# A change to a kernel

A Trainium2 kernel in Tile for eight cores. Each change is traced through the code before it is run; then its result is given, and at the end why.

## The inputs

From the reference program:

~~~python
kernel_name = 'mk_vit_tower_d1_tok_img1024_r4_765c38'
~~~

The reference program's inputs, by name, type and shape, before any split over the cores:

~~~text
x: bfloat16 [16, 3, 96, 96]
L0_tok_W: bfloat16 [256, 768]
L0_tok_b: bfloat16 [256]
L0_tok_class_token: bfloat16 [1, 1, 256]
L0_tok_pos_embedding: bfloat16 [1, 37, 256]
L0_attn_Wq: bfloat16 [256, 1024]
L0_attn_bq: bfloat16 [1024]
L0_attn_Wk: bfloat16 [256, 1024]
L0_attn_bk: bfloat16 [1024]
L0_attn_Wv: bfloat16 [256, 1024]
L0_attn_bv: bfloat16 [1024]
L0_attn_Wo: bfloat16 [1024, 256]
L0_attn_bo: bfloat16 [256]
L0_ffn_router_w: bfloat16 [256, 8]
L0_ffn_router_b: bfloat16 [8]
L0_ffn_w1: bfloat16 [8, 256, 1024]
L0_ffn_b1: bfloat16 [8, 1024]
L0_ffn_w2: bfloat16 [8, 1024, 256]
L0_ffn_b2: bfloat16 [8, 256]
~~~

## The kernel

This version passes the check below.

~~~python
from contextlib import ExitStack
import numpy as np
import ml_dtypes
import concourse.bass as bass
from concourse import mybir
from concourse.masks import make_identity
BF = mybir.dt.bfloat16
F32 = mybir.dt.float32
AF = mybir.ActivationFunctionType
ALU = mybir.AluOpType
AX = mybir.AxisListType
ET = mybir.EngineType
ALL = ("core_a", "core_b", "hbm")
GROUPS = [list(range(8))]
T = 74
N = 37
CAP = 93
BIG = 512.0
PW = (48, 56, 56, 56, 40)
PO = tuple(slice(sum(PW[:k]), sum(PW[:k + 1])) for k in range(len(PW)))
C_SEL, C_TRI, C_IOTA, C_NI = 0, 128, 202, 298
C_END = 384
BANK = {2: 2, 0: 3, 4: 4, 1: 5, 3: 6, 5: 7}
def input_shard_spec():
    return {
        "x": (ALL, None, None, None),
        "L0_ffn_w1": (ALL, None, None),
        "L0_ffn_b1": (ALL, None),
        "L0_ffn_w2": (ALL, None, None),
        "L0_ffn_b2": (ALL, None),
    }
def _consts():
    c = np.zeros((128, C_END), np.float32)
    for n in range(T):
        i = n % N
        c[i, C_SEL + n] = 1.0
        c[37 if i == 0 else 38, C_SEL + n] = 1.0
    a = np.arange(T)
    c[:T, C_TRI:C_TRI + T] = (a[:, None] < a[None, :]) - BIG * np.eye(T)
    c[:, C_IOTA:C_IOTA + CAP] = np.arange(CAP)[None, :]
    for j in range(N):
        c[j, C_NI + j] = -1.0
        c[64 + j, C_NI + N + j] = -1.0
    return c.astype(ml_dtypes.bfloat16)
def kernel(tc, ins, outs):
    nc = tc.nc
    ins = {k: v[tuple(slice(None) for _ in v.shape)] for k, v in ins.items()}
    out = outs[0][:, :, :]
    consts = nc.inline_tensor(_consts(), name="cst")
    with (
        tc.sbuf_pool(name="sb", bufs=1) as sb,
        tc.psum_pool(name="pp", bufs=1) as pp,
        nc.allow_low_precision(reason="bf16 operands"),
        tc.manual_schedule(engines={ET.PE, ET.Activation, ET.DVE, ET.Pool, ET.SP}),
    ):
        _body(tc, nc, ins, out, consts, sb, pp)
def _body(tc, nc, ins, out, consts, sb, pp):
    starters = {}
    keep = []
    def st(shape, dt, name):
        return sb.tile(shape, dt, name=name)
    def bank(slot, name, shape=(128, 512), dt=F32):
        keep.append(pp.tile(list(shape), dt, name=name, offset=2048 * BANK[slot], bufs=1))
        return keep[-1]
    def pair(slot, name):
        keep.append(pp.tile([128, 2, 512], F32, name=name, offset=2048 * BANK[slot], bufs=1))
        return keep[-1]
    def mm(o, lhsT, rhs, key):
        p0 = o.base_partition()
        q = tuple(range(p0 // 32, (p0 + o.shape[0] - 1) // 32 + 1))
        d = starters.setdefault(key if isinstance(key, str) else id(key), {})
        first = [x for x in q if x in d]
        assert len(first) in (0, len(q))
        nc.tensor.matmul(o, lhsT, rhs, start=not first, stop=True, skip_group_check=True)
        for x in q:
            d[x] = True
    xs = st([72, 768], BF, "xs")
    xr = st([72, 6, 128], BF, "xr")
    wn = st([128, 2, 768], BF, "wn")
    cst = st([128, C_END], BF, "cst")
    pb = st([128, 256], BF, "pb")
    wq = st([128, 2, 1024], BF, "wq")
    wk = st([128, 2, 1024], BF, "wk")
    wv = st([128, 2, 1024], BF, "wv")
    wo = st([128, 8, 256], BF, "wo")
    w1 = st([128, 2, 1024], BF, "w1")
    w2 = st([128, 8, 256], BF, "w2")
    rw = st([128, 2, 8], BF, "rw")
    bk = st([128, 128], BF, "bk")
    bv = st([128, 1024], BF, "bv")
    bq = st([128, 1024], BF, "bq")
    b1 = st([128, 1024], BF, "b1")
    bs = st([128, 512], BF, "bs")
    rb = st([T, 8], BF, "rb")
    bo, b2 = bs[:, 0:256], bs[:, 256:512]
    def kxm(nm):
        a = ins[nm] if "attn" in nm else ins[nm][0]
        return a.rearrange("(c p) d -> p c d", p=128)
    nc.scalar.preload_act_table_set("natural_log_exp_and_others")
    nc.vector.memset(pb[:], 0.0)
    nc.sync.dma_start(out=xs[:], in_=ins["x"].rearrange("b c (g p) w -> (b c g) (p w)", p=8))
    nc.scalar.dma_start(out=wn[:, 0], in_=ins["L0_tok_W"][0:128, :])
    nc.sync.dma_start(out=wn[:, 1], in_=ins["L0_tok_W"][128:256, :])
    nc.scalar.dma_start(out=cst[:], in_=consts[:, :])
    nc.scalar.dma_start(out=rw[:], in_=ins["L0_ffn_router_w"].rearrange("(c p) d -> p c d", p=128))
    wos = st([128, 256], BF, "wos")
    identt = st([128, 128], BF, "ident")
    make_identity(nc, identt[:])
    nc.gpsimd.dma_start(out=pb[37:38, :], in_=ins["L0_tok_class_token"][0])
    nc.gpsimd.dma_start(out=pb[38:39, :], in_=ins["L0_tok_b"].unsqueeze(0))
    ident = identt[:]
    sel = cst[:, C_SEL:C_SEL + T]
    tri = cst[0:T, C_TRI:C_TRI + T]
    iota = cst[:, C_IOTA:C_IOTA + CAP]
    negI = [cst[b * 64:b * 64 + N, C_NI + b * N:C_NI + b * N + N] for b in range(2)]
    iota2 = st([T, CAP, 2], BF, "iota2")
    hT = st([128, 8, 128], BF, "hT")
    ones = st([128, 256], BF, "ones")
    nc.vector.memset(ones[:], 1.0)
    stt = {}
    for tag in "ab":
        stt[tag] = st([T, 5, 3], F32, "stt" + tag)
        nc.vector.memset(stt[tag][:, 4, 0:2], 0.0)
        nc.vector.memset(stt[tag][:, 4, 2:3], 256e-5)
    pT = st([128, 6, T], BF, "pT")
    nc.vector.memset(pT[:].rearrange("p k (b t) -> p k b t", b=2)[:, :, :, 0:1], 0.0)
    xnT = st([128, 2, 128], BF, "xnT")
    nc.vector.memset(xnT[:, :, N:64], 0.0)
    nc.vector.memset(bv[:], 0.0)
    nc.vector.memset(bk[:], 0.0)
    nc.vector.memset(bq[:], 0.0)
    fours = st([128, 64], BF, "fours")
    nc.vector.memset(fours[:], BIG / 128)
    c256 = st([128, 128], BF, "c256")
    nc.vector.memset(c256[:], 1.0 / 256)
    nc.vector.memset(bs[:], 0.0)
    pid = nc.vector.partition_id()
    def half(w, nm, hf):
        nc.sync.dma_start(out=w[:, :, hf * 512:hf * 512 + 512], in_=kxm(nm)[:, :, hf * 512:hf * 512 + 512])
    nc.sync.dma_start(out=pb[0:37, :], in_=ins["L0_tok_pos_embedding"][0])
    half(wk, "L0_attn_Wk", 0)
    half(wq, "L0_attn_Wq", 0)
    nc.gpsimd.dma_start(out=bv[0:1, :], in_=ins["L0_attn_bv"].unsqueeze(0))
    nc.gpsimd.dma_start(out=bq[0:1, :], in_=ins["L0_attn_bq"].unsqueeze(0))
    pidp = nc.gpsimd.partition_id()
    nc.gpsimd.dma_start(out=wos[:], in_=ins["L0_attn_Wo"][bass.ds(pidp * 128, 128), :])
    nc.sync.dma_start(out=bo[0:1, :], in_=ins["L0_attn_bo"].unsqueeze(0))
    nc.sync.dma_start(out=b2[0:1, :], in_=ins["L0_ffn_b2"])
    half(wk, "L0_attn_Wk", 1)
    half(wq, "L0_attn_Wq", 1)
    half(wv, "L0_attn_Wv", 0)
    half(wv, "L0_attn_Wv", 1)
    for w, nm, ends in ((wo, "L0_attn_Wo", (4, 8)), (w1, "L0_ffn_w1", (1, 2)), (w2, "L0_ffn_w2", (2, 4, 6, 8))):
        for lo, hi in zip((0,) + ends, ends):
            nc.sync.dma_start(out=w[:, lo:hi], in_=kxm(nm)[:, lo:hi])
    nc.gpsimd.dma_start(out=rb[0:T, :], in_=ins["L0_ffn_router_b"].unsqueeze(0).to_broadcast([T, 8]))
    wall = st([128, 8, 16], BF, "wall")
    NP = len(PW)
    xall = st([T, 8, 256], BF, "xall")
    mall = st([T, 8, 8], BF, "mall")
    oall = [st([CAP, 8, PW[k]], BF, f"oall{k}") for k in range(NP)]
    fall = st([T, 8, 256], BF, "fall")
    cm = tc.collective(replica_groups=GROUPS, shared_outs=[wall[:], mall[:], xall[:], fall[:]] + [o[:] for o in oall], sems=4 + NP)
    cc = cm.__enter__()
    sw, s0, s1, s2 = cc.sems[0:4]
    so = cc.sems[4:]
    def warm(o, n, cols=256):
        for _ in range(n):
            nc.tensor.matmul(o[:, 0:cols], ones[:, 0:128], ones[:, 0:cols], start=True, stop=True, skip_group_check=True)
    hps = [pp.tile([128, 512], F32, name=f"h{q}", offset=2048 * q, bufs=1) for q in range(2)]
    hx = [hps[q][0:T, 0:128] for q in range(2)]
    cols = [slice(0, 128), slice(128, 256)]
    warm(bank(5, "w0"), 8)
    for q in range(2):
        warm(hps[q], 1, 128)
    xrv = xr[:].rearrange("r w (p q) -> r w p q", p=8)
    xv = xs[:].rearrange("r (p w q) -> r w p q", p=8, w=6)
    nc.scalar.copy(xrv[:, 4:6], xv[:, 4:6])
    nc.scalar.dma_start(out=bk[0:8, :], in_=ins["L0_attn_bk"].rearrange("(c p) -> c p", p=128))
    for k in range(2):
        nc.vector.tensor_copy(xrv[:, 2 * k:2 * k + 2], xv[:, 2 * k:2 * k + 2])
    wT = st([128, 6, 256], BF, "wT")
    def wtrans(dh, hk):
        t = [bank((2, 4, 0, 2)[2 * dh + hk], f"wa{dh}{hk}", (128, 3, 64), BF), bank((3, 5, 1, 3)[2 * dh + hk], f"wb{dh}{hk}", (128, 3, 64), BF)]
        for kt in range(3):
            for r in range(2):
                for c in range(2):
                    k0 = (hk * 3 + kt) * 128 + c * 64
                    nc.tensor.transpose(t[r][c * 64:c * 64 + 64, kt, :], wn[r * 64:r * 64 + 64, dh, k0:k0 + 64], ident[r * 64:r * 64 + 64, r * 64:r * 64 + 64])
        for r in range(2):
            d0 = dh * 128 + r * 64
            (nc.scalar.copy, nc.vector.tensor_copy)[r](wT[:, 3 * hk:3 * hk + 3, d0:d0 + 64], t[r][:])
    xT = [bank(q, f"xT{q}", (128, 3, 72), BF) for q in range(2)]
    for gw in range(6):
        nc.tensor.transpose(xT[gw // 3][:, gw % 3, :], xr[:, gw, :], ident[0:72, 0:72])
    for q in range(2):
        for b in range(2):
            for half in range(2):
                o = pT[:].rearrange("p (c hf) t -> p c hf t", hf=2)[:, :, half, b * N + 1:b * N + 37].rearrange("p c (g w) -> p c g w", w=6)[:, :, :, q * 3:q * 3 + 3]
                i = xT[q][:].rearrange("p w (b c g h) -> p b h c g w", b=2, c=3, h=2)[:, b, half]
                (nc.vector.tensor_copy, nc.scalar.copy)[q](o, i)
    for dh in range(2):
        for hk in range(2):
            wtrans(dh, hk)
        nc.vector.memset(b1[:, dh * 512:dh * 512 + 512], 0.0)
    for q in range(2):
        for kt in range(6):
            mm(hx[q], pT[:, kt, :], wT[:, kt, cols[q]], hps[q])
        mm(hx[q], sel, pb[:, cols[q]], hps[q])
    def stats(tag, lv, mv):
        rs = st([T, 1], F32, "rs" + tag)
        for q in range(2):
            nc.vector.bn_stats(stt[tag][:, 2 * q:2 * q + 2].rearrange("p g s -> p (g s)"), hx[q])
        nc.vector.bn_aggr(mv, stt[tag][:])
        nc.scalar.activation(lv, mv[:, 1:2], AF.Ln)
        if tag == "a":
            nc.scalar.copy(biasT[:], btb[:, 0:16])
        nc.scalar.activation(rs[:], lv, AF.Exp, scale=-0.5)
        return rs
    q_ps = [bank(2, "q0"), bank(4, "q1")]
    v_ps = [bank(3, "v0"), bank(5, "v1")]
    biasT = st([128, 16], F32, "biasT")
    rwf = st([128, 2, 8], F32, "rwf")
    xm = st([T, 256], BF, "xm")
    xn = st([T, 256], BF, "xn")
    for hf in range(2):
        mm(v_ps[hf][0:101, :], ones[:, 0:101], bv[:, hf * 512:hf * 512 + 512], v_ps[hf])
    btb = bank(0, "btb")
    mm(btb[:, 0:8], bk[:], ident[:, 0:8], btb)
    for q in range(2):
        mm(btb[:, 8:16], c256[:], rw[:, q, :], btb)
    for q in range(2):
        mm(q_ps[q][:, 296:424], wos[:, cols[q]], ident, q_ps[q])
    for hf in range(2):
        for c4 in range(4):
            c = hf * 4 + c4
            mm(q_ps[hf][:, c4 * T:c4 * T + T], bq[:, c * 128:c * 128 + 128], ones[:, 0:T], q_ps[hf])
    wh = st([128, 2, 128 + T], BF, "wh")
    hbT = wh[:, :, 128:128 + T]
    mv = st([T, 2], F32, "mva")[:]
    rs = stats("a", bank(1, "lva")[0:T, 0:1], mv)
    rwc = st([128, 2, 2, 8], BF, "rwc")
    nc.gpsimd.tensor_tensor(rwf[:], rw[:], biasT[:, 8:16].unsqueeze(1).to_broadcast([128, 2, 8]), op=ALU.subtract)
    nc.gpsimd.tensor_copy(rwc[:, :, 0], rwf[:])
    nc.gpsimd.tensor_tensor(rwc[:, :, 1], rwf[:], rwc[:, :, 0], op=ALU.subtract)
    nc.gpsimd.dma_start(out=b1[0:1, :], in_=ins["L0_ffn_b1"])
    for q in range(2):
        nc.vector.tensor_scalar(xm[:, cols[q]], hx[q], mv[:, 0:1], None, op0=ALU.subtract)
    nc.vector.tensor_scalar(xn[:, cols[0]], xm[:, cols[0]], rs[:], None, op0=ALU.mult)
    nc.vector.tensor_scalar(xn[:, cols[1]], xm[:, cols[1]], rs[:], None, op0=ALU.mult)
    xo = xnT[:].rearrange("p q (b t) -> p q b t", b=2)[:, :, :, 0:N]
    for q in range(2):
        mm(q_ps[q][:, 424:424 + T], xm[:, cols[q]], ident[0:T, 0:T], q_ps[q])
        mm(q_ps[q][:, 424:424 + T], bo[:, cols[q]], ones[:, 0:T], q_ps[q])
    for q in range(2):
        tpq = bank(q, f"tp{q}", (128, T), BF)
        nc.tensor.transpose(tpq[:], xn[:, cols[q]], ident[0:T, 0:T])
        i = tpq[:].rearrange("p (b t) -> p b t", b=2)
        if q == 0:
            nc.scalar.copy(xo[:, q], i)
        else:
            nc.vector.tensor_copy(xo[:, q], i)
    for q in range(2):
        mm(hx[q], ones[:, 0:T], bo[:, cols[q]], hps[q])
    for q in range(2):
        nc.scalar.copy(wh[:, q], q_ps[q][:, 296:424 + T])
    wr_ps = hps[1][:, 496:512]
    wrl = st([128, 16], F32, "wrl")
    wrf = st([128, 8], F32, "wrf")
    wr = st([128, 2, 8], BF, "wr")
    HC = 4 * N
    qT = [st([128, 4 * T + 32], BF, f"qT{hf}") for hf in range(2)]
    for hf in range(2):
        nc.vector.memset(qT[hf][:, 4 * T:], 0.0)
    kT = [st([128, 4 * T], BF, f"kT{hf}") for hf in range(2)]
    v = st([128, 1024], BF, "v")
    aT = st([128, 8, T], BF, "aT")
    MW = (64, 37)
    pt = {}
    k_ps = [None, None]
    def qk(hf, which, lo=0, hi=4):
        w = (wq, wk)[which]
        if which == 1 and lo == 0:
            k_ps[hf] = bank(hf, f"k{hf}")
        ps = (q_ps, k_ps)[which][hf]
        for q in range(2):
            for c4 in range(lo, hi):
                c = hf * 4 + c4
                mm(ps[:, c4 * T:c4 * T + T], w[:, q, c * 128:c * 128 + 128], xo[:, q], ps)
        s = slice(hf * 4 + lo, hf * 4 + hi)
        sT = slice(lo * T, hi * T)
        i = ps[:, lo * T:hi * T]
        if which == 0:
            nc.scalar.copy(qT[hf][:, sT], i)
        else:
            nc.vector.tensor_tensor(kT[hf][:, sT].rearrange("p (c t) -> p c t", t=T), i.rearrange("p (c t) -> p c t", t=T), biasT[:, s].unsqueeze(2).to_broadcast([128, hi - lo, T]), op=ALU.add)
    def vmm(hf, q, eng=None):
        ps = v_ps[hf]
        s = slice(hf * 512, hf * 512 + 512)
        mm(ps[0:101, :], xnT[:, q, 0:101], wv[:, q, s], ps)
        if eng:
            eng(v[0:101, s], ps[0:101, :])
    S_ps = {}
    def scores(hf):
        S = S_ps[hf] = pair((2, 4)[hf], f"s{hf}")
        for which in range(2):
            for c4 in range(4):
                for b in range(2):
                    for par in range(2):
                        r0 = par * 64
                        g = b if which else b ^ par
                        l, r = (kT[hf], qT[hf]) if which else (qT[hf], kT[hf])
                        t0 = c4 * T + b * N
                        mm(S[g * 64:g * 64 + MW[g], par, which * 256 + c4 * N:which * 256 + c4 * N + N], l[r0:r0 + 64, t0:t0 + MW[g]], r[r0:r0 + 64, t0:t0 + N], f"s{hf}{par}")
    ms = {}
    def rowmax(hf):
        m = ms[hf] = st([128, 2, 4], BF, f"m{hf}")
        nc.vector.tensor_reduce(m[0:101], S_ps[hf][0:101, :, 0:HC].rearrange("p a (c j) -> p a c j", j=N), axis=AX.X, op=ALU.max)
    pt = {}
    def probs(hf):
        S = S_ps[hf]
        for c4 in range(4):
            for b in range(2):
                for par in range(2):
                    g = b ^ par
                    mm(S[b * 64:b * 64 + MW[b], par, 256 + c4 * N:256 + c4 * N + N], ms[hf][g * 64:g * 64 + N, par, c4:c4 + 1].to_broadcast([N, MW[b]]), negI[g], f"s{hf}{par}")
        p = pt[hf] = st([128, 2, HC], BF, f"p{hf}")
        nc.scalar.activation(p[0:101], S[0:101, :, 256:256 + HC], AF.Exp)
    o_ps = {}
    l_ps = {}
    ld = {}
    rd = {}
    def sums(hf):
        if hf:
            ld[0] = pair(4, "l1")
            l = l_ps[1] = [ld[0][:, b, 0:HC] for b in range(2)]
        else:
            l = l_ps[0] = [h[:, 128:128 + HC] for h in hps]
        for par in range(2):
            for b in range(2):
                nc.tensor.matmul(l[b][par * 64:par * 64 + 64], ones[b * 64:b * 64 + N, 0:64], pt[hf][b * 64:b * 64 + N, par], start=hf == 1, stop=True, skip_group_check=True)
    def log0(b):
        nc.scalar.activation(l_ps[0][b], l_ps[0][b], AF.Ln)
    def recip0():
        rd[0] = st([128, 2, HC], F32, "rd0")
        for b in range(2):
            nc.scalar.activation(rd[0][:, b], l_ps[0][b], AF.Exp, scale=-1.0)
    halves = [slice(0, HC // 2), slice(HC // 2, HC)]
    def recip1():
        l = ld[0]
        d = [st([128, 2, HC // 2], F32, f"ld{k}")[:] for k in range(2)]
        rd[1] = st([128, 2, HC], F32, "rd1")
        for k in range(2):
            nc.scalar.activation(d[k], l[:, :, halves[k]], AF.Ln)
        for k in range(2):
            nc.scalar.activation(rd[1][:, :, halves[k]], d[k], AF.Exp, scale=-1.0)
    def values(hf):
        o = o_ps[hf] = pair((2, 3)[hf], f"o{hf}")
        for c4 in range(4):
            for b in range(2):
                for par in range(2):
                    hd = (hf * 4 + c4) * 2 + par
                    mm(o[par * 64:par * 64 + 64, b, c4 * N:c4 * N + N], v[b * 64:b * 64 + N, hd * 64:hd * 64 + 64], pt[hf][b * 64:b * 64 + N, par, c4 * N:c4 * N + N], f"o{hf}{b}")
    def norm(hf):
        for s in halves:
            c = slice(hf * 4 + s.start // N, hf * 4 + s.stop // N)
            nc.vector.tensor_tensor(aT[:, c, :].rearrange("p c (b i) -> p b c i", b=2), o_ps[hf][:, :, s].rearrange("p b (c i) -> p b c i", i=N), rd[hf][:, :, s].rearrange("p b (c i) -> p b c i", i=N), op=ALU.mult)
    def vcopy(hf, lo=0, hi=512):
        nc.vector.tensor_copy(v[0:101, hf * 512 + lo:hf * 512 + hi], v_ps[hf][0:101, lo:hi])
    qk(0, 1)
    qk(0, 0)
    qk(1, 1)
    qk(1, 0)
    for q in range(2):
        nc.tensor.matmul(wr_ps, wh[:, q, 0:128], rwc[:, q].rearrange("p k e -> p (k e)"), start=False, stop=True, skip_group_check=True)
    nc.scalar.copy(wrl[:], wr_ps)
    nc.gpsimd.tensor_tensor(wrf[:], wrl[:, 0:8], wrl[:, 8:16], op=ALU.add)
    nc.gpsimd.tensor_copy(wr[:, 0], wrf[:])
    nc.gpsimd.tensor_tensor(wr[:, 1], wrf[:], wr[:, 0], op=ALU.subtract)
    scores(0)
    rowmax(0)
    vmm(0, 0)
    scores(1)
    rowmax(1)
    for k in range(2):
        s = slice(8 * k, 8 * k + 8)
        cc.remote_dma_broadcast_einops(wall[:, :, s], wr[:].rearrange("p k e -> p (k e)")[:, s], remote_sem=sw, repeat="R p f -> S p R f")
    probs(0)
    vmm(0, 1)
    vcopy(0)
    vmm(1, 0)
    sums(0)
    log0(0)
    probs(1)
    vmm(1, 1)
    vcopy(1)
    log0(1)
    recip0()
    values(0)
    sums(1)
    recip1()
    norm(0)
    values(1)
    def wo_rows(*qc):
        for q, cs in qc:
            for c in cs:
                mm(hx[q], aT[:, c, :], wo[:, c, cols[q]], hps[q])
    lg = bank(4, "lg")
    def wo_lg(cs):
        for k in range(2):
            for c in cs:
                mm(lg[0:T, 0:8], aT[:, c, :], wall[:, c, k * 8:k * 8 + 8], lg)
    wo_rows((0, (0, 1)), (1, (0, 1)))
    wo_rows((0, (2, 3)), (1, (2, 3)))
    norm(1)
    nc.vector.tensor_copy(iota2[:], iota[0:T].unsqueeze(2).to_broadcast([T, CAP, 2]))
    wo_rows((0, (4, 5)), (1, (4,)))
    wo_rows((0, (6, 7)), (1, (5, 6, 7)))
    for q in range(2):
        for k in range(2):
            mm(lg[0:T, 0:8], hbT[:, q, :], rwc[:, q, k, :], lg)
    cc.wait_inc(sw, 32, acquire=[wall[:]])
    wo_lg(range(8))
    xm2 = st([T, 128], BF, "xm2")
    mv = st([T, 2], F32, "mvb")[:]
    rs = stats("b", bank(5, "lvb")[0:T, 0:1], mv)
    nc.vector.tensor_scalar(xm2[:], hx[0], mv[:, 0:1], None, op0=ALU.subtract)
    lgt = st([T, 8], F32, "lgt")
    nc.vector.scalar_tensor_tensor(lgt[:], lg[0:T, 0:8], rs[:], rb[:], op0=ALU.mult, op1=ALU.add)
    nmr = st([T, 1], F32, "nmr")
    nc.vector.tensor_scalar(nmr[:], mv[:, 0:1], rs[:], -1.0, op0=ALU.mult, op1=ALU.mult)
    warm(bank(0, "wx"), 4)
    xb = st([T, 256], BF, "xb")
    XC = 84
    xc = [slice(0, XC), slice(XC, 256)]
    nc.scalar.activation(xb[:, 0:XC], xm2[:, 0:XC], AF.Copy, scale=rs[:])
    nc.scalar.activation(xb[:, 128:256], hx[1], AF.Identity, scale=rs[:], bias=nmr[:])
    m8 = st([T, 8], F32, "m8")
    nc.vector.max(m8[:], lgt[:])
    mask = st([T, 8], BF, "mask")
    nc.vector.tensor_scalar(mask[:], lgt[:], m8[:, 1:2], None, op0=ALU.is_ge)
    nc.vector.tensor_scalar(xb[:, XC:128], xm2[:, XC:128], rs[:], None, op0=ALU.mult)
    nm = st([T, 1], F32, "nm")
    nc.vector.tensor_scalar(nm[:], m8[:, 0:1], -1.0, None, op0=ALU.mult)
    ge = st([T, 8], F32, "ge")
    gs = st([T, 1], F32, "gs")
    nc.scalar.activation(ge[:], lgt[:], AF.Exp, bias=nm[:], accum_out=gs[:])
    nc.scalar.preload_act_table(AF.Gelu)
    gr = st([T, 1], F32, "gr")
    nc.vector.reciprocal(gr[:], gs[:])
    gw = st([T, 8], F32, "gw")
    nc.vector.tensor_scalar(gw[:], ge[:], gr[:], None, op0=ALU.mult)
    keys = [bank(0, "key0"), bank(2, "key1")]
    kvs = [k[0:T, 0:32] for k in keys]
    fs = [bank(4, "f0"), bank(5, "f1")]
    def fbias(c):
        f = fs[c // 2]
        mm(f[:, (c % 2) * CAP:(c % 2) * CAP + CAP], b1[:, c * 128:c * 128 + 128], ones[:, 0:CAP], f)
    for c in range(4):
        fbias(c)
    for q in range(2):
        mm(kvs[q], ones[:, 0:T], fours[:, 0:32], keys[q])
    hres = st([T, 256], F32, "hres")
    for q in range(2):
        nc.scalar.copy(hres[:, cols[q]], hx[q])
    eo = [hps[k][:, 320:320 + PW[k]] for k in range(2)]
    def eo_mm(k, lhsT, rhs):
        nc.tensor.matmul(eo[k], lhsT, rhs[:, PO[k]], start=False, stop=True, skip_group_check=True)
    warm(bank(1, "we"), 7)
    Sa = st([T, 3, CAP], BF, "Sa")
    Sd = st([T, 1, CAP], BF, "Sd")
    Sb = st([T, CAP, 2], BF, "Sb")
    Sc = [st([T, CAP], BF, f"Sc{k}") for k in range(2)]
    kb = st([T, 4], F32, "kb")
    kbh = st([T, 2], BF, "kbh")
    SoT = st([CAP, 8, 128], BF, "SoT")
    nc.gpsimd.memset(SoT[:, :, T:128], 0.0)
    nc.gpsimd.memset(hT[:, :, CAP:128], 0.0)
    kall = st([T, 64], F32, "kall")
    ko = st([T, 8], F32, "ko")
    k3 = [kv.rearrange("p (r e) -> p r e", e=8) for kv in kvs]
    def onehot(o, lo, n):
        kk = k3[0][:, lo:lo + n, bass.ds(pid, 1)].to_broadcast([T, n, CAP])
        nc.vector.tensor_tensor(o[:], iota[0:T].unsqueeze(1).to_broadcast([T, n, CAP]), kk, op=ALU.is_equal)
    with ExitStack() as stack:
        stack.push(cm)
        cc.remote_dma_broadcast_einops(xall[:, :, xc[0]], xb[:, xc[0]], remote_sem=s1, repeat="R p f -> S p R f")
        cc.remote_dma_broadcast_einops(mall[:], mask[:], remote_sem=s0, repeat="R p f -> S p R f")
        cc.remote_dma_broadcast_einops(xall[:, :, xc[1]], xb[:, xc[1]], remote_sem=s1, repeat="R p f -> S p R f")
        cc.wait_inc(s0, 16, acquire=[mall[:]])
        mf = mall[:].rearrange("p r e -> p (r e)")
        for q in range(2):
            mm(kvs[q], tri, mf[:, 32 * q:32 * q + 32], keys[q])
            for d in range(1, 4 + 4 * q):
                lo = max(d, 4 * q)
                mm(keys[q][0:T, 8 * lo - 32 * q:32], ones[0:T, 0:T], mf[:, 8 * (lo - d):8 * (4 + 4 * q - d)], keys[q])
        onehot(Sa, 0, 3)
        nc.vector.tensor_copy(kb[:].unsqueeze(2), k3[1][:, :, bass.ds(pid, 1)])
        nc.gpsimd.tensor_scalar(Sc[1][:], iota[0:T, :], kb[:, 3:4], None, op0=ALU.is_equal)
        nc.vector.tensor_copy(kbh[:].unsqueeze(2), k3[1][:, 0:2, bass.ds(pid, 1)])
        onehot(Sd, 3, 1)
        nc.vector.tensor_tensor(Sb[:], iota2[:], kbh[:].unsqueeze(1).to_broadcast([T, CAP, 2]), op=ALU.is_equal)
        nc.vector.tensor_scalar(Sc[0][:], iota[0:T, :], kb[:, 2:3], None, op0=ALU.is_equal)
        St = [Sa[:, 0], Sa[:, 1], Sa[:, 2], Sd[:, 0], Sb[:, :, 0], Sb[:, :, 1], Sc[0][:], Sc[1][:]]
        cc.wait_inc(s1, 32, acquire=[xall[:]])
        for q in range(2):
            nc.vector.tensor_copy(kall[:, 32 * q:32 * q + 32], kvs[q])
        nc.vector.tensor_copy(ko[:].unsqueeze(1), kall[:].rearrange("p (r e) -> p r e", e=8)[:, bass.ds(pid, 1), :])
        warm(bank(3, "wf"), 1)
        xg = [bank(3, "xg0"), bank(1, "xg1")]
        for r in range(8):
            for dc in range(2):
                mm(xg[dc][:, 0:CAP], xall[:, r, dc * 128:dc * 128 + 128], St[r], xg[dc])
        fs += [bank(0, "f2"), bank(2, "f3")]
        for c in range(4, 8):
            fbias(c)
        for k in range(2):
            eo_mm(k, ones[:, 0:128], b2)
        xgT = st([128, 2, CAP], BF, "xgT")
        nc.vector.tensor_copy(xgT[:, 0, :], xg[0][:, 0:CAP])
        nc.scalar.copy(xgT[:, 1, :], xg[1][:, 0:CAP])
        eok = [bank(3, "eo2"), bank(1, "eo3"), bank(4, "eo4")]
        eo += [e[:, 0:PW[2 + k]] for k, e in enumerate(eok)]
        for c2 in range(4):
            f = fs[c2]
            for q in range(2):
                for j in range(2):
                    c = c2 * 2 + j
                    mm(f[:, j * CAP:j * CAP + CAP], w1[:, q, c * 128:c * 128 + 128], xgT[:, q, :], f)
            if c2 == 3:
                for k in range(3):
                    mm(eo[2 + k], ones[:, 0:128], b2[:, PO[2 + k]], eok[k])
            nc.scalar.activation(hT[:, c2 * 2:c2 * 2 + 2, 0:CAP], f[:, 0:2 * CAP].rearrange("p (c t) -> p c t", c=2), AF.Gelu)
        So = st([T, 8, CAP], BF, "So")
        for e in range(8):
            nc.vector.tensor_scalar(So[:, e, :], iota[0:T, :], ko[:, e:e + 1], gw[:, e:e + 1], op0=ALU.is_equal, op1=ALU.mult)
        sp = [bank((0, 5)[k], f"sot{k}", (128, 4, T), BF) for k in range(2)]
        eb = st([CAP, 256], BF, "eb")
        def out_pieces(kjs):
            for k, j in kjs:
                for c in (2 * j, 2 * j + 1):
                    eo_mm(k, hT[:, c, :], w2[:, c, :])
                if j == 3:
                    (nc.scalar.copy, nc.vector.tensor_copy)[k % 2](eb[:, PO[k]], eo[k][0:CAP])
        out_pieces(((0, 0), (1, 0), (2, 0), (3, 0), (4, 0), (0, 1), (1, 1), (0, 2), (1, 2), (0, 3), (1, 3), (2, 1), (2, 2), (2, 3), (3, 1), (3, 2), (3, 3)))
        for e in range(8):
            nc.tensor.transpose(sp[e // 4][0:CAP, e % 4, :], So[:, e, :], ident[0:T, 0:T])
        for k, cp in enumerate((nc.scalar.copy, nc.vector.tensor_copy)):
            cp(SoT[:, 4 * k:4 * k + 4, 0:T], sp[k][0:CAP])
        out_pieces(((4, 1), (4, 2), (4, 3)))
        for n in range(NP):
            cc.remote_dma_broadcast_einops(oall[n][:], eb[:, PO[n]], remote_sem=so[n], repeat="R p f -> S p R f")
        for n in range(NP):
            cc.wait_inc(so[n], 16, acquire=[oall[n][:]])
        fo = [st([T, PW[n]], BF, f"fo{n}") for n in range(NP)]
        for n in range(NP):
            cb_ps = bank((2, 3, 1, 4, 0)[n], f"cmb{n}")
            for e in range(8):
                mm(cb_ps[:, 0:PW[n]], SoT[:, e, :], oall[n][:, e, :], cb_ps)
            nc.vector.tensor_tensor(fo[n][:], cb_ps[0:T, 0:PW[n]], hres[:, PO[n]], op=ALU.add)
        for n in range(NP):
            cc.remote_dma_broadcast_einops(fall[:, :, PO[n]], fo[n][:], remote_sem=s2, repeat="R p f -> S p R f")
        cc.wait_inc(s2, 16 * NP, acquire=[fall[:]])
    nc.sync.dma_start(out=out.rearrange("b n d -> (b n) d").rearrange("(r p) d -> p r d", p=T), in_=fall[:])
~~~

## The check

Each version is built for the chip and then run in the instruction-level simulator with its race detector on. The run must end, and the outputs must be finite and agree with the reference within bounds. A version can fail by a data race, a semaphore race, a deadlock, NaN or inf, wrong values, a read of memory that it has not written, or a refusal by the build. The simulator fills memory that was never written with NaN and refuses most reads of bytes that still belong to an earlier tile. Tile gives a tile its slot at its first write; tiles of one tag take their slots in the order in which the code first writes them, while other ready work may be reordered; a deadlock over slots is found when the kernel is built.

## Change 1, to the kernel above

~~~diff
--- before.py
+++ after.py
@@ -205,8 +205,8 @@
         nc.vector.memset(b1[:, dh * 512:dh * 512 + 512], 0.0)
     for q in range(2):
         for kt in range(6):
-            mm(hx[q], pT[:, kt, :], wT[:, kt, cols[q]], hps[q])
-        mm(hx[q], sel, pb[:, cols[q]], hps[q])
+            mm(hx[q], pT[:, kt, :], wT[:, kt, cols[q]], f"h{q}")
+        mm(hx[q], sel, pb[:, cols[q]], f"h{q}")
     def stats(tag, lv, mv):
         rs = st([T, 1], F32, "rs" + tag)
         for q in range(2):
@@ -244,8 +244,10 @@
     nc.gpsimd.tensor_copy(rwc[:, :, 0], rwf[:])
     nc.gpsimd.tensor_tensor(rwc[:, :, 1], rwf[:], rwc[:, :, 0], op=ALU.subtract)
     nc.gpsimd.dma_start(out=b1[0:1, :], in_=ins["L0_ffn_b1"])
-    for q in range(2):
-        nc.vector.tensor_scalar(xm[:, cols[q]], hx[q], mv[:, 0:1], None, op0=ALU.subtract)
+    hp = pp.tile([128, 2, 512], F32, name="hp", offset=0, bufs=1)
+    hps = [hp[:, q] for q in range(2)]
+    hx[:] = [h[0:T, 0:128] for h in hps]
+    nc.vector.tensor_scalar(xm[:].rearrange("t (q d) -> t q d", q=2), hp[0:T, :, 0:128], mv[:, 0:1], None, op0=ALU.subtract)
     nc.vector.tensor_scalar(xn[:, cols[0]], xm[:, cols[0]], rs[:], None, op0=ALU.mult)
     nc.vector.tensor_scalar(xn[:, cols[1]], xm[:, cols[1]], rs[:], None, op0=ALU.mult)
     xo = xnT[:].rearrange("p q (b t) -> p q b t", b=2)[:, :, :, 0:N]
@@ -261,7 +263,7 @@
         else:
             nc.vector.tensor_copy(xo[:, q], i)
     for q in range(2):
-        mm(hx[q], ones[:, 0:T], bo[:, cols[q]], hps[q])
+        mm(hx[q], ones[:, 0:T], bo[:, cols[q]], f"h{q}")
     for q in range(2):
         nc.scalar.copy(wh[:, q], q_ps[q][:, 296:424 + T])
     wr_ps = hps[1][:, 496:512]
@@ -343,8 +345,7 @@
         nc.scalar.activation(l_ps[0][b], l_ps[0][b], AF.Ln)
     def recip0():
         rd[0] = st([128, 2, HC], F32, "rd0")
-        for b in range(2):
-            nc.scalar.activation(rd[0][:, b], l_ps[0][b], AF.Exp, scale=-1.0)
+        nc.scalar.activation(rd[0][:], hp[:, :, 128:128 + HC], AF.Exp, scale=-1.0)
     halves = [slice(0, HC // 2), slice(HC // 2, HC)]
     def recip1():
         l = ld[0]
@@ -404,7 +405,7 @@
     def wo_rows(*qc):
         for q, cs in qc:
             for c in cs:
-                mm(hx[q], aT[:, c, :], wo[:, c, cols[q]], hps[q])
+                mm(hx[q], aT[:, c, :], wo[:, c, cols[q]], f"h{q}")
     lg = bank(4, "lg")
     def wo_lg(cs):
         for k in range(2):
@@ -463,6 +464,7 @@
     hres = st([T, 256], F32, "hres")
     for q in range(2):
         nc.scalar.copy(hres[:, cols[q]], hx[q])
+    hps = [pp.tile([128, 512], F32, name=f"e{q}", offset=2048 * q, bufs=1) for q in range(2)]
     eo = [hps[k][:, 320:320 + PW[k]] for k in range(2)]
     def eo_mm(k, lhsT, rhs):
         nc.tensor.matmul(eo[k], lhsT, rhs[:, PO[k]], start=False, stop=True, skip_group_check=True)
~~~

### Trace

1. The hunks, in order.
- Hunk 1: the patch-embedding `mm` calls and the `sel` call change key from `hps[q]` to the strings `"h0"`, `"h1"`. Same PSUM bytes (banks 0 and 1, columns 0:128, partitions 0:74).
- Hunk 2: a new tile `hp`, `[128, 2, 512]` F32 at `offset=0`, covering banks 0 and 1. `hps` is rebound to its two halves, `hx[:]` is replaced in place, and two subtracts become one over `hp[0:T, :, 0:128]`.
- Hunk 3: the `bo` matmuls use the string key.
- Hunk 4: `recip0` becomes one Exp over `hp[:, :, 128:128 + HC]`.
- Hunk 5: `wo_rows` uses the string key.
- Hunk 6: after `hres`, two new tiles `e0`, `e1` at offsets 0 and 2048. `eo` is taken from them.

2. Keys. `mm` uses `key if isinstance(key, str) else id(key)`. The other string keys are `s00`..`s11` and `o00`..`o11`, so `h0` and `h1` collide with nothing. First call, q=0, kt=0: quadrants 0, 1, 2 (74 partitions), none in `d`, so start is True. kt=1 through 5 and `sel` get start False. The later `bo` and `wo_rows` calls find all three quadrants in `d` and also get start False. The start flags therefore match the earlier version, and the sum is meant to carry on from tile `h0` into tile `hp` without a fresh start. A rebound `hps[q]` under an id key would have restarted the sum; the strings prevent that.

3. Which tiles lie over banks 0 and 1? `BANK = {2: 2, 0: 3, 4: 4, 1: 5, 3: 6, 5: 7}` sends every `bank` and `pair` call to bank 2 or above: `pair(2)` takes 2 and 3, `pair(4)` takes 4 and 5, `pair(3)` takes 6 and 7. So banks 0 and 1 belong only to `h0`, `h1`, then `hp`, then `e0`, `e1`. Total space: `hp` is 2 x 512 x 4 = 4096 bytes per partition, exactly those two banks, nothing beyond.

4. Names. `stats` reads `hx[q]` at call time. For "a" it runs before hunk 2 and reads views of `h0` and `h1`. For "b" it runs after and reads views of `hp`. `sums(0)` closes over `hps` and is called before hunk 6, so it sees the halves of `hp`. `wr_ps` is taken after the rebinding, from `hp` half 1, columns 496:512. All resolve, and the in-place `hx[:] =` keeps closures consistent.

5. Operand shapes. The subtract reads [74, 2, 128] with steps 512 and 1, writes `xm` viewed as [74, 2, 128], one PSUM tensor input and a pointer scalar in SBUF. The partition comes from dim 0 and the bank step is a free-dimension step, which the Trainium skill's PSUM page reports as landing in the next bank of the same partition. The Exp reads [128, 2, 148] into `rd[0]` of that same shape; `recip1` already reads two banks in one instruction. Shapes are sound.

6. Who writes `hp` before its first read? Run the program order around hunk 2. The writes of columns 0:128 are `warm(hps[q], 1, 128)` and seven `mm` calls per q, all through `h0` and `h1`. Then `stats("a")` reads them through `h0` and `h1`. Then `hp` is made by `pp.tile(...)`, which writes nothing. The next instruction touching it is
`nc.vector.tensor_scalar(xm[:]..., hp[0:T, :, 0:128], mv[:, 0:1], ...)`, a read.
The first write through `hp` is the later `mm(hx[q], ones[:, 0:T], bo[:, cols[q]], f"h{q}")`, after the `xm` subtract and the `xn` transposes.

7. Does anything hand the bytes of `h0` and `h1` over to `hp`? A tile gets its place at its first write, and `hp` has none by then. At the subtract the 2 x 128 columns hold the tokens, but they were written under `h0` and `h1`; a shared offset makes the addresses equal, not the tile. The simulator refuses most reads of bytes that still belong to an earlier tile. No copy, memset or matmul through `hp` stands between its creation and this read, on any schedule. The line that would close the suspicion is missing.

8. Do the other overlaid tiles show that such a carry-over works? `s0` over `q0` and `k0`: `scores` writes first, under a fresh key, so start is True. `l1` over bank 4 and 5 is written by `sums(1)` with `start=hf == 1`, True. `lg`, `f0`, `xg0` and `cmb0` all start with a matmul under a fresh key. Each overlay is written as the new tile before it is read; `hp` is the one that inherits values.

9. Ordering of those bytes as a race question: the subtract takes `mv`, which comes from `bn_stats` on `hx[q]`, which follows the PE writes. The matmul data has therefore landed when the subtract runs, so a pure race with PE is closed by that chain. The fault is one of ownership, not of timing.

10. Hunk 6. `e0` and `e1` are first touched by `eo_mm(k, ones[:, 0:128], b2)` with start False, a write into columns 320:368 and 320:376. The starts seen on these banks, `warm` over 128 partitions and the embedding's first `mm`, clear whole-bank bits; `l` uses 128:276 and `wr_ps` 496:512, so 320 onward has clear bits and is overwritten. `hres` copies columns 0:128 before, under `hp`, and the first read of `eo` follows its writes. This overlay is write-first, so it does not repeat step 6.

11. Weighing. Keys, shapes, bank space, closures and the `e` tiles hold. The subtract reads `hp` with no write of its own while the data belongs to `h0` and `h1`; that is met on every schedule and before anything else changed can matter. A refusal already at build is the lesser alternative. The forecast is a refused read of another tile's bytes.

Verdict before the run: it reads memory that it has not written, or goes out of bounds (chance of passing: 7 in 100).

### Result

The version read memory that it had not written, or went out of bounds.

~~~text
concourse.bass_interp.WorkerFailure: Worker process crashed during simulation: 1 (exit code 1), 2 (exit code 1), 3 (exit code 1), 4 (exit code 1), 5 (exit code 1), 6 (exit code 1), 7 (exit code 1), 8 (exit code 1)
Worker 1 raised RuntimeError: Attempt to read data for psum tensor hp_347 (id: 20) accessed memory that's potentially conflicting with
- h0_194 (line 170, id: 1)
- h1_195 (line 170, id: 2)
~~~

## Trying a fix

Steps 6 and 7 found this: the refused read of hp_347 (id 20) is the merged subtract, and h0_194 (id 1) and h1_195 (id 2), both from line 170, still own the bytes. The token sums must be written through hp itself, so hp has to exist before the first warm matmul.

~~~diff
--- before.py
+++ after.py
@@ -168,5 +168,6 @@
         for _ in range(n):
             nc.tensor.matmul(o[:, 0:cols], ones[:, 0:128], ones[:, 0:cols], start=True, stop=True, skip_group_check=True)
-    hps = [pp.tile([128, 512], F32, name=f"h{q}", offset=2048 * q, bufs=1) for q in range(2)]
+    hp = pp.tile([128, 2, 512], F32, name="hp", offset=0, bufs=1)
+    hps = [hp[:, q] for q in range(2)]
     hx = [hps[q][0:T, 0:128] for q in range(2)]
     cols = [slice(0, 128), slice(128, 256)]
@@ -245,7 +246,4 @@
     nc.gpsimd.tensor_tensor(rwc[:, :, 1], rwf[:], rwc[:, :, 0], op=ALU.subtract)
     nc.gpsimd.dma_start(out=b1[0:1, :], in_=ins["L0_ffn_b1"])
-    hp = pp.tile([128, 2, 512], F32, name="hp", offset=0, bufs=1)
-    hps = [hp[:, q] for q in range(2)]
-    hx[:] = [h[0:T, 0:128] for h in hps]
     nc.vector.tensor_scalar(xm[:].rearrange("t (q d) -> t q d", q=2), hp[0:T, :, 0:128], mv[:, 0:1], None, op0=ALU.subtract)
     nc.vector.tensor_scalar(xn[:, cols[0]], xm[:, cols[0]], rs[:], None, op0=ALU.mult)
@@ -467,6 +465,6 @@
     hps = [pp.tile([128, 512], F32, name=f"e{q}", offset=2048 * q, bufs=1) for q in range(2)]
     eo = [hps[k][:, 320:320 + PW[k]] for k in range(2)]
-    def eo_mm(k, lhsT, rhs):
-        nc.tensor.matmul(eo[k], lhsT, rhs[:, PO[k]], start=False, stop=True, skip_group_check=True)
+    def eo_mm(k, lhsT, rhs, start=False):
+        nc.tensor.matmul(eo[k], lhsT, rhs[:, PO[k]], start=start, stop=True, skip_group_check=True)
     warm(bank(1, "we"), 7)
     Sa = st([T, 3, CAP], BF, "Sa")
@@ -518,5 +516,5 @@
             fbias(c)
         for k in range(2):
-            eo_mm(k, ones[:, 0:128], b2)
+                eo_mm(k, ones[:, 0:128], b2, start=True)
         xgT = st([128, 2, CAP], BF, "xgT")
         nc.vector.tensor_copy(xgT[:, 0, :], xg[0][:, 0:CAP])
~~~

All uses of hx up to hres now name one tile, so neither merged read crosses owners; it still fills banks 0 and 1. The tiles e0 and e1 also inherited written-bits; a starting b2 matmul over all 128 partitions removes that dependence, and hres has already read the old sums. The remaining risk is tracking across two banks in one tile, or a hidden ordering fault. A pass is likely. Chance of passing: 86 in 100.

The patched version passed the check.

The run confirms that writing the token sums through `hp` itself ends the refusal, with both merged instructions kept; the patched version was not run on a chip. The patch mends the ownership that the check tracks. Apart from the start flags on `b2`, the same instructions work on the same addresses, so by the code it gives a chip nothing new to compute and mainly quiets the check. The `start=True` on the `b2` matmuls was not tested alone, and step 10 gives it no need. In the cause, "the first warm matmul" is wrong: that one writes `w0`; `warm(hps[q], 1, 128)` is meant. The message names no instruction, so the subtract is read from the code.

## Why change 1 failed

The deciding rule, given with the check and confirmed by the refusal, is that most reads of bytes that still belong to an earlier tile are refused, the subtract's here among them; a shared offset passes no ownership. Before the change the subtracts read `hx[q]`, views of the very tiles that the matmuls had written.

On a chip this read looks harmless (not run): the addresses are the same, and the subtract needs `mv`, computed by `bn_stats` from both halves after the PE writes. Only the checker objects.

The trace in hindsight. Steps 6 and 7 decided it, and they hold.

One attribution is wrong: step 5 credits the PSUM page with the measured step into the next bank, which the SBUF page of the Trainium skill reports; the fact itself stands. The counts hold: seven `mm` calls per half, 4096 bytes, `eo` columns 320:368 and 320:376, and slots all at bank 2 or above.

The result settles step 11's alternative: the build accepted the kernel and the simulator's workers refused the read. The patched version keeps the `e0` and `e1` tiles, the string keys and both two-bank instructions, so the check accepts the keys and shapes that steps 2 and 5 cleared. It starts `e0` and `e1` with `start=True`, so its run does not test step 10's reading that `start=False` finds clear bits there. Step 9's view that the fault is ownership and not timing agrees with the message.

To carry over. When a new tile is laid at a fixed offset over earlier tiles, for instance to give a wider view, check that some instruction writes each byte through the new tile before it is read. If the values must carry over, look for whether they are written through the new tile in the first place; that it shares their address is not enough.
